# Extra TensorE matmuls after the late count in each step of the sort pass

A Trainium2 kernel in raw Bass, reviewed for correctness before it was run.

## The reference

~~~python
import numpy as np
import jax
import jax.numpy as jnp
def _softmax(x, axis=-1):
    return jax.nn.softmax(x, axis=axis)
def _gelu(x):
    return jax.nn.gelu(x, approximate=True)
def _silu(x):
    return jax.nn.silu(x)
def _sigmoid(x):
    return jax.nn.sigmoid(x)
def _layernorm(x, axis=-1, eps=1e-05):
    m = jnp.mean(x, axis=axis, keepdims=True)
    v = jnp.var(x, axis=axis, keepdims=True)
    return (x - m) / jnp.sqrt(v + eps)
def _scatter_add(tgt, idx, src, axis=0):
    return tgt.at[idx].add(src)
def _segment_sum(src, seg, n):
    return jax.ops.segment_sum(src, seg, n)
kernel_name = 'mk_gnn_resnorm_d4_gnn_r8_561e7b'
def setup_inputs(seed: int=0):
    np.random.seed(seed)
    _w = jnp.asarray
    def _rec_inputs():
        import jax
        import jax.numpy as jnp
        _gk = jax.random.key(seed)
        x = -0.0009044 + 1 * jax.random.normal(jax.random.fold_in(_gk, 1), (12500, 16), jnp.float32)
        _s = jax.random.randint(jax.random.fold_in(_gk, 2), (200000,), 0, 12500, jnp.int32)
        _d = jax.random.randint(jax.random.fold_in(_gk, 3), (200000,), 0, 12500, jnp.int32)
        _loop = jnp.arange(12500, dtype=jnp.int32)
        src = jnp.concatenate([_s, _d, _loop])
        dst = jnp.concatenate([_d, _s, _loop])
        _o = jnp.argsort(dst, stable=True)
        src = src[_o]
        dst = dst[_o]
        edge_attr_16 = -0.00010739 + 0.99994 * jax.random.normal(jax.random.fold_in(_gk, 12), (412500, 16), jnp.float32)
        edge_type_8 = jax.random.randint(jax.random.fold_in(_gk, 14), (412500,), 0, 8, jnp.int32)
        return (x, src, dst, edge_attr_16, edge_type_8)
    x, src, dst, edge_attr_16, edge_type_8 = _rec_inputs()
    def _L0_gnn_setup():
        import jax, jax.numpy as jnp
        import numpy as np
        N_NODES = 12500
        N_EDGES = 125000
        MSG_DIM = 16
        HID_DIM = 16
        N_EDGE_TYPE = 8
        key = jax.random.key(seed)
        ks = jax.random.split(key, 9)
        features = jax.random.normal(ks[0], (N_NODES, HID_DIM), dtype=jnp.float32)
        edge_src = jax.random.randint(ks[1], (N_EDGES,), 0, N_NODES, dtype=jnp.int32)
        edge_dst = jax.random.randint(ks[2], (N_EDGES,), 0, N_NODES, dtype=jnp.int32)
        edge_type = jax.random.randint(ks[3], (N_EDGES,), 0, N_EDGE_TYPE, dtype=jnp.int32)
        edge_emb = jax.random.normal(ks[4], (N_EDGE_TYPE, MSG_DIM * HID_DIM), dtype=jnp.float32) * 0.1
        s = 1.0 / np.sqrt(HID_DIM)
        w_ih = jax.random.uniform(ks[5], (3 * HID_DIM, MSG_DIM), minval=-s, maxval=s, dtype=jnp.float32)
        w_hh = jax.random.uniform(ks[6], (3 * HID_DIM, HID_DIM), minval=-s, maxval=s, dtype=jnp.float32)
        b_ih = jax.random.uniform(ks[7], (3 * HID_DIM,), minval=-s, maxval=s, dtype=jnp.float32)
        b_hh = jax.random.uniform(ks[8], (3 * HID_DIM,), minval=-s, maxval=s, dtype=jnp.float32)
        return {'features': features, 'edge_src': edge_src, 'edge_dst': edge_dst, 'edge_type': edge_type, 'edge_emb': edge_emb, 'w_ih': w_ih, 'w_hh': w_hh, 'b_ih': b_ih, 'b_hh': b_hh}
    _L0_gnn_all = _L0_gnn_setup()
    _L0_gnn_in = {k: v for k, v in _L0_gnn_all.items() if k in ('edge_emb', 'w_ih', 'w_hh', 'b_ih', 'b_hh')}
    del _L0_gnn_all
    def _L1_gnn_setup():
        import jax, jax.numpy as jnp
        import numpy as np
        IN_FEATS = 16
        OUT_FEATS = 16
        EDGE_FEATS = 16
        N_NODES = 6250
        N_EDGES = 100000
        key = jax.random.key(seed)
        k = jax.random.split(key, 7)
        feat = jax.random.normal(k[0], (N_NODES, IN_FEATS), dtype=jnp.float32)
        efeat = jax.random.normal(k[1], (N_EDGES, EDGE_FEATS), dtype=jnp.float32)
        We = jax.random.normal(k[2], (EDGE_FEATS, IN_FEATS * OUT_FEATS), dtype=jnp.float32) * 0.1
        be = jax.random.normal(k[3], (IN_FEATS * OUT_FEATS,), dtype=jnp.float32) * 0.1
        bias = jax.random.normal(k[4], (OUT_FEATS,), dtype=jnp.float32) * 0.1
        src = jax.random.randint(k[5], (N_EDGES,), 0, N_NODES, dtype=jnp.int64 if jax.config.jax_enable_x64 else jnp.int32)
        dst = jnp.sort(jax.random.randint(k[6], (N_EDGES,), 0, N_NODES, dtype=jnp.int64 if jax.config.jax_enable_x64 else jnp.int32))
        return {'feat': feat, 'efeat': efeat, 'We': We, 'be': be, 'bias': bias, 'src': src, 'dst': dst, 'num_nodes': N_NODES}
    _L1_gnn_all = _L1_gnn_setup()
    _L1_gnn_in = {k: v for k, v in _L1_gnn_all.items() if k in ('We', 'be', 'bias')}
    del _L1_gnn_all
    def _L2_gnn_setup():
        import jax, jax.numpy as jnp
        import numpy as np
        NUM_ENTITIES = 12500
        NUM_RELATIONS = 8
        NUM_CLASSES = 16
        HIDDEN = 16
        NUM_EDGES = 400000
        def rgcn_conv(x, src, dst, edge_type, W, root, bias):
            num_nodes = x.shape[0]
            x_src = x[src]
            msg = jnp.zeros((src.shape[0], W.shape[2]), x.dtype)
            for r in range(NUM_RELATIONS):
                msg = msg + jnp.where((edge_type == r)[:, None], x_src @ W[r], jnp.zeros((), x.dtype))
            cnt = jnp.zeros((num_nodes, NUM_RELATIONS), x.dtype).at[dst, edge_type].add(1.0)
            norm = 1.0 / jnp.maximum(cnt[dst, edge_type], 1.0)
            agg = jax.ops.segment_sum(msg * norm[:, None], dst, num_segments=num_nodes)
            return agg + x @ root + bias
        key = jax.random.key(seed)
        ks = jax.random.split(key, 9)
        s = 1.0 / np.sqrt(HIDDEN)
        edge_index = jax.random.randint(ks[0], (2, NUM_EDGES), 0, NUM_ENTITIES, dtype=jnp.int32)
        edge_type = jax.random.randint(ks[1], (NUM_EDGES,), 0, NUM_RELATIONS, dtype=jnp.int32)
        return {'embed': jax.random.normal(ks[2], (NUM_ENTITIES, HIDDEN), jnp.float32), 'W1': jax.random.normal(ks[3], (NUM_RELATIONS, HIDDEN, HIDDEN), jnp.float32) * s, 'root1': jax.random.normal(ks[4], (HIDDEN, HIDDEN), jnp.float32) * s, 'b1': jnp.zeros((HIDDEN,), jnp.float32), 'W2': jax.random.normal(ks[5], (NUM_RELATIONS, HIDDEN, NUM_CLASSES), jnp.float32) * s, 'root2': jax.random.normal(ks[6], (HIDDEN, NUM_CLASSES), jnp.float32) * s, 'b2': jnp.zeros((NUM_CLASSES,), jnp.float32), 'edge_index': edge_index, 'edge_type': edge_type}
    _L2_gnn_all = _L2_gnn_setup()
    _L2_gnn_in = {k: v for k, v in _L2_gnn_all.items() if k in ('W1', 'root1', 'b1', 'W2', 'root2', 'b2')}
    del _L2_gnn_all
    def _L3_gnn_setup():
        import jax, jax.numpy as jnp
        import numpy as np
        STALK_DIM = 16
        N_NODES = 6250
        N_EDGES = 50000
        HIDDEN = 64
        key = jax.random.key(seed)
        k1, k2, k3, k4 = jax.random.split(key, 4)
        d = STALK_DIM
        x = jax.random.normal(k1, (N_NODES, d), dtype=jnp.float32)
        edge_index = jax.random.randint(k2, (2, N_EDGES), 0, N_NODES, dtype=jnp.int64)
        W1 = jax.random.normal(k3, (HIDDEN, 2 * d), dtype=jnp.float32) * (1.0 / np.sqrt(2 * d))
        b1 = jnp.zeros((HIDDEN,), dtype=jnp.float32)
        W2 = jax.random.normal(k4, (d, HIDDEN), dtype=jnp.float32) * (1.0 / np.sqrt(HIDDEN))
        b2 = jnp.zeros((d,), dtype=jnp.float32)
        return {'x': x, 'edge_index': edge_index, 'W1': W1, 'b1': b1, 'W2': W2, 'b2': b2}
    _L3_gnn_all = _L3_gnn_setup()
    _L3_gnn_in = {k: v for k, v in _L3_gnn_all.items() if k in ('W1', 'b1', 'W2', 'b2')}
    del _L3_gnn_all
    return {'x': x, 'src': src, 'dst': dst, 'edge_attr_16': edge_attr_16, 'edge_type_8': edge_type_8, 'L0_gnn_edge_emb': _L0_gnn_in['edge_emb'], 'L0_gnn_w_ih': _L0_gnn_in['w_ih'], 'L0_gnn_w_hh': _L0_gnn_in['w_hh'], 'L0_gnn_b_ih': _L0_gnn_in['b_ih'], 'L0_gnn_b_hh': _L0_gnn_in['b_hh'], 'L1_gnn_We': _L1_gnn_in['We'], 'L1_gnn_be': _L1_gnn_in['be'], 'L1_gnn_bias': _L1_gnn_in['bias'], 'L2_gnn_W1': _L2_gnn_in['W1'], 'L2_gnn_root1': _L2_gnn_in['root1'], 'L2_gnn_b1': _L2_gnn_in['b1'], 'L2_gnn_W2': _L2_gnn_in['W2'], 'L2_gnn_root2': _L2_gnn_in['root2'], 'L2_gnn_b2': _L2_gnn_in['b2'], 'L3_gnn_W1': _L3_gnn_in['W1'], 'L3_gnn_b1': _L3_gnn_in['b1'], 'L3_gnn_W2': _L3_gnn_in['W2'], 'L3_gnn_b2': _L3_gnn_in['b2']}
def reference(x, src, dst, edge_attr_16, edge_type_8, L0_gnn_edge_emb, L0_gnn_w_ih, L0_gnn_w_hh, L0_gnn_b_ih, L0_gnn_b_hh, L1_gnn_We, L1_gnn_be, L1_gnn_bias, L2_gnn_W1, L2_gnn_root1, L2_gnn_b1, L2_gnn_W2, L2_gnn_root2, L2_gnn_b2, L3_gnn_W1, L3_gnn_b1, L3_gnn_W2, L3_gnn_b2):
    import jax
    import jax.numpy as jnp
    def _L0_gnn_ref(features, edge_src, edge_dst, edge_type, edge_emb, w_ih, w_hh, b_ih, b_hh):
        import jax, jax.numpy as jnp
        import numpy as np
        N_NODES = 12500
        N_EDGES = 125000
        MSG_DIM = 16
        HID_DIM = 16
        N_EDGE_TYPE = 8
        n_nodes = features.shape[0]
        A = edge_emb[edge_type].reshape(-1, MSG_DIM, HID_DIM)
        h_src = features[edge_src]
        msg = jnp.einsum('emh,eh->em', A, h_src)
        m = jax.ops.segment_sum(msg, edge_dst, num_segments=n_nodes)
        gi = m @ w_ih.T + b_ih
        gh = features @ w_hh.T + b_hh
        i_r, i_z, i_n = jnp.split(gi, 3, axis=-1)
        h_r, h_z, h_n = jnp.split(gh, 3, axis=-1)
        r = jax.nn.sigmoid(i_r + h_r)
        z = jax.nn.sigmoid(i_z + h_z)
        n = jnp.tanh(i_n + r * h_n)
        h_new = (1.0 - z) * n + z * features
        return h_new
    def _L1_gnn_ref(feat, efeat, We, be, bias, src, dst, num_nodes):
        import jax, jax.numpy as jnp
        import numpy as np
        IN_FEATS = 16
        OUT_FEATS = 16
        EDGE_FEATS = 16
        N_NODES = 6250
        N_EDGES = 100000
        w = (efeat @ We + be).reshape(-1, IN_FEATS, OUT_FEATS)
        m = jnp.einsum('ei,eio->eo', feat[src], w)
        neigh = jax.ops.segment_sum(m, dst, num_segments=num_nodes)
        return neigh + feat + bias
    def _L2_gnn_ref(embed, W1, root1, b1, W2, root2, b2, edge_index, edge_type):
        import jax, jax.numpy as jnp
        import numpy as np
        NUM_ENTITIES = 12500
        NUM_RELATIONS = 8
        NUM_CLASSES = 16
        HIDDEN = 16
        NUM_EDGES = 400000
        def rgcn_conv(x, src, dst, edge_type, W, root, bias):
            num_nodes = x.shape[0]
            x_src = x[src]
            msg = jnp.zeros((src.shape[0], W.shape[2]), x.dtype)
            for r in range(NUM_RELATIONS):
                msg = msg + jnp.where((edge_type == r)[:, None], x_src @ W[r], jnp.zeros((), x.dtype))
            cnt = jnp.zeros((num_nodes, NUM_RELATIONS), x.dtype).at[dst, edge_type].add(1.0)
            norm = 1.0 / jnp.maximum(cnt[dst, edge_type], 1.0)
            agg = jax.ops.segment_sum(msg * norm[:, None], dst, num_segments=num_nodes)
            return agg + x @ root + bias
        src, dst = (edge_index[0], edge_index[1])
        h = rgcn_conv(embed, src, dst, edge_type, W1, root1, b1)
        h = jax.nn.relu(h)
        h = rgcn_conv(h, src, dst, edge_type, W2, root2, b2)
        return jax.nn.log_softmax(h, axis=1)
    def _L3_gnn_ref(x, edge_index, W1, b1, W2, b2):
        import jax, jax.numpy as jnp
        import numpy as np
        STALK_DIM = 16
        N_NODES = 6250
        N_EDGES = 50000
        HIDDEN = 64
        d = x.shape[1]
        n = x.shape[0]
        src, dst = (edge_index[0], edge_index[1])
        xs, xd = (x[src], x[dst])
        def reflection(a, b):
            h = jax.nn.relu(jnp.concatenate([a, b], axis=1) @ W1.T + b1)
            return h @ W2.T + b2
        def householder(v):
            vn = v / jnp.maximum(jnp.linalg.norm(v, axis=1, keepdims=True), 1e-12)
            return jnp.eye(d, dtype=v.dtype)[None] - 2.0 * vn[:, :, None] * vn[:, None, :]
        F_s = householder(reflection(xs, xd))
        F_d = householder(reflection(xd, xs))
        L_sd = -jnp.einsum('eki,ekj->eij', F_s, F_d)
        ones_e = jnp.ones(src.shape[0], dtype=x.dtype)
        deg = jnp.zeros(n, dtype=x.dtype).at[src].add(ones_e).at[dst].add(ones_e)
        deg_inv_sqrt = 1.0 / jnp.sqrt(jnp.maximum(deg, 1e-05))
        coef = deg_inv_sqrt[src] * deg_inv_sqrt[dst]
        msg_s = coef[:, None] * jnp.einsum('eij,ej->ei', L_sd, xd)
        msg_d = coef[:, None] * jnp.einsum('eji,ej->ei', L_sd, xs)
        out = x - jnp.zeros_like(x).at[src].add(msg_s) - jnp.zeros_like(x).at[dst].add(msg_d)
        return jax.nn.relu(out)
    edge_index = jnp.stack([src, dst])
    x = _layernorm(x + _L0_gnn_ref(x, src, dst, edge_type_8, L0_gnn_edge_emb, L0_gnn_w_ih, L0_gnn_w_hh, L0_gnn_b_ih, L0_gnn_b_hh), axis=-1)
    x = _layernorm(x + _L1_gnn_ref(x, edge_attr_16, L1_gnn_We, L1_gnn_be, L1_gnn_bias, src, dst, 12500), axis=-1)
    x = _layernorm(x + _L2_gnn_ref(x, L2_gnn_W1, L2_gnn_root1, L2_gnn_b1, L2_gnn_W2, L2_gnn_root2, L2_gnn_b2, edge_index, edge_type_8), axis=-1)
    x = _layernorm(x + _L3_gnn_ref(x, edge_index, L3_gnn_W1, L3_gnn_b1, L3_gnn_W2, L3_gnn_b2), axis=-1)
    return x
_drawn_inputs = setup_inputs
def setup_inputs(seed=0):
    import zlib
    import numpy as np
    out = dict(_drawn_inputs(seed))
    spreads = {'L2_gnn_b1': (0.0, 0.1),
     'L2_gnn_b2': (0.0, 0.1),
     'L3_gnn_b1': (0.0, 0.399),
     'L3_gnn_b2': (0.0, 0.34)}
    factors = {'L1_gnn_bias': 3.838}
    for name, (base, spread) in spreads.items():
        noise = np.random.default_rng([zlib.crc32(name.encode()), seed]).standard_normal(out[name].shape)
        drawn = base * np.exp(spread * noise) if base else spread * noise
        out[name] = jnp.asarray(drawn.astype(out[name].dtype))
    for name, factor in factors.items():
        out[name] = (out[name] * factor).astype(out[name].dtype)
    return out
~~~

## The kernel before

This version passed the check below.

Parts that the change does not touch are left out, as marked.

~~~python
from contextlib import ExitStack, contextmanager
import concourse.bass as bass
import concourse.mybir as mybir
import numpy as np
F32, I32, BF16 = mybir.dt.float32, mybir.dt.int32, mybir.dt.bfloat16
F16, F8, I16 = mybir.dt.float16, mybir.dt.float8e4, mybir.dt.int16
ALU = mybir.AluOpType
ACT = mybir.ActivationFunctionType
AX = mybir.AxisListType
P = 128
N_NODES = 12500
N_EDGES = 412500
D = 16
TYPES = 8
BLOCKS = -(-N_NODES // P)
NODE_PAD = BLOCKS * P
JUNK = NODE_PAD - 1
LAST_NODES = N_NODES - (BLOCKS - 1) * P
REAL_TILES = -(-N_EDGES // P)
LOAD_GROUPS = -(-REAL_TILES // P)
TILES = LOAD_GROUPS * P
LAST_FULL = N_EDGES // P - (LOAD_GROUPS - 1) * P
LAST_EDGES = N_EDGES % P
G = 4
Q = 4
QUADS = -(-BLOCKS // Q)
C = 5
SPARE = 3
FIFTH = 3277
RING = 8
ATTR_TILES = TILES
GROUP = 320
GROUPS = N_NODES // GROUP
SELF = GROUPS
NT = GROUPS + 1
BATCH = 10
BATCHES = NT // BATCH
SPREAD = 3
HOTS = GROUPS * SPREAD + 1
SLOTS = QUADS * P * NT
TRASH = SLOTS + TILES * P
RW = D + 5
ST_SEL = HOTS * P
ST_KIND = ST_SEL + NT * P
ST_CODE = ST_KIND + NT * 8
ST_SELT = ST_CODE + NT * 4
ST_BYTES = ST_SELT + NT * P
NOWHERE = 1000000.0
ATTR_SHARE = 18
SORT_SHARE = 15
LOCAL = 4095
T_BIG = 4096.0
ONES = 2
XW = D + ONES
AW = D + 1
X3W = 20
HID = 64
EPS = 1e-5
EVEN = "the count is even, and the loop goes by twos"
assert all(n * FIFTH >> 14 == n // C for n in range(TILES + C)) and (TILES + C) * FIFTH < 1 << 24
BOUNDED = "a block's range ends with the last tile, and a step or two of pads follow"
def memory(nc, ctx):
    m = type("Memory", (), {})()
    m.dma_sem = lambda name: ctx.enter_context(nc.semaphore(name))
    sb = lambda name, shape, dt=F32: ctx.enter_context(nc.sbuf_tensor(name, shape, dt))
# ... lines 66 to 70 left out
    m.ident = sb("ident", [P, P])
    m.ident_b = sb("ident_b", [P, P], BF16)
    m.ident_h = sb("ident_h", [P, P], F16)
    m.upper = sb("upper", [P, P])
    m.upper_b = sb("upper_b", [P, P], BF16)
    m.ones_b = sb("ones_b", [P, P], BF16)
    m.lower = sb("lower", [P, P])
# ... lines 78 to 107 left out
def memory_after_sort(nc, ctx, m):
    sb = lambda name, shape, dt=F32: ctx.enter_context(nc.sbuf_tensor(name, shape, dt))
# ... lines 110 to 115 left out
def stage_semaphores(nc, prefix):
    with ExitStack() as ctx:
        used = []
        def sem(name):
            used.append(ctx.enter_context(nc.semaphore(f"{prefix}_{name}")))
# ... lines 121 to 127 left out
def load_and_constants(nc, m, e, a, tables, rec, spills):
    with ExitStack() as ctx:
        sb = lambda name, shape, dt=F32: ctx.enter_context(nc.sbuf_tensor(name, shape, dt))
        pb = lambda name, shape: ctx.enter_context(nc.psum_tensor(name, shape, F32))
# ... lines 132 to 168 left out
        with nc.Block() as block:
# ... lines 170 to 301 left out
            def _(dve):
# ... lines 303 to 329 left out
                dve.wait_ge(consts_made, 4)
                v.tensor_copy(m.ident_b[:, :], m.ident[:, :])
                wide = [P, BLOCKS, LOAD_GROUPS]
                per_tile = lambda t: t[:, :].unsqueeze(1).to_broadcast(wide)
# ... lines 334 to 405 left out
                link(v.tensor_scalar(e.key[:, :], ia, float(P * NT), None, ALU.mult))
                link(v.tensor_tensor(e.key[:, :], e.key[:, :], fa[:, :], ALU.add))
                link(v.tensor_scalar(fa[:, :], e.fields[:, :, 1], float(N_NODES), NOWHERE, ALU.is_ge, ALU.mult))
                link(v.tensor_tensor(e.key[:, :], e.key[:, :], fa[:, :], ALU.add))
                link(v.tensor_copy(m.ident_h[:, :], m.ident[:, :]))
                link(v.tensor_copy(m.upper_b[:, :], m.upper[:, :]))
                v.memset(m.ones_b[:, :], 1.0)
def sort_pass(nc, m, e, attr, rec, lines, stream, tail):
    with ExitStack() as ctx:
        sb = lambda n, shape, dt=F32: ctx.enter_context(nc.sbuf_tensor(f"sort_{n}", shape, dt))
        pb = lambda n, shape: ctx.enter_context(nc.psum_tensor(f"sort_{n}", shape, F32))
        sem = ctx.enter_context(stage_semaphores(nc, "sort"))
        ring = sb("ring", [P, RING, Q, C, RW])
        idx = sb("idx", [P, RING, Q, C], I32)
        keys = sb("keys", [P, RING, Q, C])
        key_bias = sb("key_bias", [P, QUADS, Q])
        hot_all = sb("hot", [P, 2, 2, Q // 2 * (C + 1) * NT], BF16)
        hots_of = hot_all.rearrange("p a w (q c g) -> p a w q c g", q=Q // 2, c=C + 1)
        row_first = sb("row_first", [P, QUADS])
        row = sb("row", [P, NT])
        base = sb("base", [P, Q, NT])
        before = sb("before", [P, Q, C, NT])
        rank, off, inside, here, slot, away, part, whole, over = (
            sb(n, [P, Q, C]) for n in ("rank", "off", "inside", "here", "slot", "away", "part", "whole", "over"))
        late_wide = sb("late", [P, Q * (C + 1)], BF16)
        late_of = late_wide.rearrange("p (q c) -> p q c", q=Q)
        late = late_of[:, :, 0:C]
        late_base = sb("late_base", [P, Q])
        none = sb("none", [P, Q, C], I32)
        trash = sb("trash", [P, Q, C])
        recb = sb("recb", [P, 2, NT, RW])
        cols = sb("cols", [P, 2, 2, 3, NT], F16)
        square = sb("square", [P, 2, NT])
        cols_t = sb("cols_t", [3 * NT, 2, P], F16)
        rows = [sb(f"rows{h}", [3, NT, 2, P], F16) for h in range(2)]
        window = sb("window", [3, SPREAD + 1, P], F16)
        window_bias = sb("window_bias", [P, SPREAD + 1])
        line_at = sb("line_at", [3, SPREAD + 3])
        made = sb("made", [P, 2, ST_BYTES // 2], BF16)
        spill_f = sb("spill_f", [1, Q])
        spill_i = sb("spill_i", [1, Q], I32)
        spill_sum = [sb(f"spill_sum{k}", [1, Q]) for k in range(2)]
        zero_rec = sb("zero_rec", [P, RW])
        ends_room = m.own48.rearrange("p b k f -> p (b k f)").bitcast(F8)
        sources = sb("sources", [P, 2, 2, SORT_SHARE], BF16)
        lo1 = [ends_room[:, h * SORT_SHARE * P:(h + 1) * SORT_SHARE * P].rearrange("p (t n) -> p t n", n=P) for h in range(2)]
        hi_at = 2 * SORT_SHARE * P
        hi1 = [ends_room[:, hi_at + h * SORT_SHARE * BLOCKS:hi_at + (h + 1) * SORT_SHARE * BLOCKS]
               .rearrange("p (t n) -> p t n", n=BLOCKS) for h in range(2)]
        HALF = Q // 2
        ps_count = pb("ps_count", [P, 2, 2, 512])
        ps_sums = ps_count[:, :, :, 0:HALF * (C + 1) * NT].rearrange("p a w (q c g) -> p a w q c g", q=HALF, c=C + 1)
        ps_before = ps_sums[:, :, :, :, 0:C, :]
        ps_total = ps_sums[:, :, :, :, C, :]
        ps_late_all = pb("ps_late", [P, 512])
        ps_cols = ps_late_all[0:3 * NT, P:3 * P].rearrange("p (w n) -> p w n", w=2)
        ps_late_sums = ps_late_all[:, 0:Q * (C + 1)].rearrange("p (q c) -> p q c", q=Q)
        ps_late = ps_late_sums[:, :, 0:C]
        ps_late_total = ps_late_sums[:, :, C]
        ps_rows = pb("ps_rows", [P, 2, 4, P])
        ps_hist = pb("ps_hist", [P, 512])
        hist = ps_hist[:, 0:BLOCKS]
        row_banks = [ps_rows.rearrange("p w k n -> p (w k) n")]
        row_banks += [ps_count[:, a, :, :].rearrange("p w (k n) -> p (w k) n", n=P) for a in range(2)]
        (keys_ready, fields_ready, idx_ready, scattered, hot_made, counted, taken, late_made, late_counted, step,
         rows_ready, rows_taken, codes_made, built, passed, sp_passed, base_made, ring_made, spill_made,
         dve_passed, pe_passed, act_passed, x_made, squares_made, kinds_made, cols_turned, cols_taken, line_made,
         sources_taken, ends_made, ends_summed, hist_done) = (
            sem(n) for n in (
                "keys_ready", "fields_ready", "idx_ready", "scattered", "hot_made", "counted", "taken", "late_made",
                "late_counted", "step", "rows_ready", "rows_taken", "codes_made", "built", "passed", "sp_passed",
                "base_made", "ring_made", "spill_made", "dve_passed", "pe_passed",
                "act_passed", "x_made", "squares_made", "kinds_made", "cols_turned", "cols_taken", "line_made",
                "sources_taken", "ends_made", "ends_summed", "hist_done"))
        landed = [m.dma_sem(f"sort_landed{k}") for k in range(2)]
        attr_in, rec_in, lines_out, stored, wiped = (
            m.dma_sem(f"sort_{n}") for n in ("attr_in", "rec_in", "lines_out", "stored", "wiped"))
        rows_in = [m.dma_sem(f"sort_rows_in{h}") for h in range(2)]
        LINKS = 14
        READY = 5 + 2 * C + Q
        WIDE = 8
        ROW_GROUPS = NT // WIDE
        SEL_T = SPREAD * ROW_GROUPS
        GROUPS_ALL = SEL_T + ROW_GROUPS
        MIDDLE = SPREAD * P // 2
        def quad_range(eng, n):
            i0 = eng.value_load(m.quad_steps[0:1, bass.ds(n, 1)], min_val=0, max_val=1 << 20)
            i1 = eng.value_load(m.quad_steps[0:1, bass.ds(n + 1, 1)], min_val=1, max_val=1 << 20)
            return i0, i1
        def first_tiles(eng, n):
            return [eng.value_load(m.quad_tile0[0:1, bass.ds(n, 1), q:q + 1].squeeze(1), min_val=0, max_val=REAL_TILES - 1)
                    for q in range(Q)]
        def all_steps(eng):
            i0 = eng.value_load(m.quad_steps[0:1, QUADS:QUADS + 1], min_val=1, max_val=1 << 20)
            i1 = eng.value_load(m.quad_steps[0:1, QUADS + 1:QUADS + 2], min_val=RING, max_val=1 << 20)
            return i0, i1
        def tiles(at, n):
            return bass.ds(nc.s_assert_within(at, 0, TILES - n, skip_runtime_bounds_check_because=BOUNDED), n)
        def local(i, i0):
            return nc.s_assert_within(i - i0, 0, TILES // C, skip_runtime_bounds_check_because=BOUNDED) & LOCAL
        def place_of(i):
            return bass.ds(i & (RING - 1), 1)
        def hots(h):
            return made[:, h, :].bitcast(F8)
        def tiles_of(n):
            w, first = n // ROW_GROUPS, WIDE * (n % ROW_GROUPS)
            return w, first, min(WIDE, (GROUPS if 0 < w < SPREAD else NT) - first)
        def row_bank(n):
            return row_banks[n % len(row_banks)]
        with nc.Block() as block:
            @block.sync
            def _(sp):
                edges = attr.rearrange("(t p) f -> p t f", p=P)
                def load_attrs(n):
                    i0, i1 = quad_range(sp, n)
                    t0 = first_tiles(sp, n)
                    with sp.Fori(i0, i1) as i:
                        sp.wait_ge(attr_in, i * (16 * Q))
                        sp.sem_inc(sp_passed, 1)
                        sp.wait_ge(scattered, i + 1)
                        sp.sem_inc(sp_passed, 1)
                        for q in range(Q):
                            sp.dma_start(ring[:, place_of(i), q, :, 0:D].squeeze(1),
                                         edges[:, tiles(t0[q] + local(i, i0) * C, C), :]).then_inc(attr_in, 16)
                def load_records(b, n, q):
                    sp.wait_ge(rec_in, b * 16)
                    sp.sem_inc(sp_passed, 1)
                    sp.wait_ge(built, b + 1)
                    sp.sem_inc(sp_passed, 1)
                    sp.dma_start(recb[:, q & 1, :, :],
                                 rec[q][0:SLOTS, :].rearrange("(n p j) f -> n p j f", p=P, j=NT)
                                 [bass.ds(n, 1), :, :, :].squeeze(0)).then_inc(rec_in, 16)
                def lay_rows(b, h):
                    sp.wait_ge(cols_taken, b + 1)
                    sp.sem_inc(sp_passed, 1)
                    sp.wait_ge(rows_ready, b * GROUPS_ALL + GROUPS_ALL)
                    sp.sem_inc(sp_passed, 1)
                    sp.dma_start(lines[h].rearrange("r j w n -> (r j) w n"), cols_t[:, :, :]).then_inc(lines_out, 16)
                    sp.wait_ge(lines_out, b * 16 + 16)
                    sp.sem_inc(sp_passed, 1)
                    sp.dma_start(rows[h][0:3, :, :, :], lines[h]).then_inc(rows_in[h], 16)
                def store(b, h):
                    sp.wait_ge(built, b + 1 + 2)
                    sp.sem_inc(sp_passed, 1)
                    sp.wait_ge(rows_taken, b * GROUPS_ALL + GROUPS_ALL + 2)
                    sp.sem_inc(sp_passed, 1)
                    sp.wait_ge(stored, b * 32 + 64)
                    sp.sem_inc(sp_passed, 1)
                    sp.dma_start(stream[bass.ds(b, 1), :, :].squeeze(0), made[:, h, 0:ST_CODE // 2]).then_inc(stored, 16)
                    sp.dma_start(tail[bass.ds(b, 1), :, :].squeeze(0), made[:, h, ST_CODE // 2:]).then_inc(stored, 16)
                def move_blocks(n, blocks):
                    _, i1 = quad_range(sp, n)
                    sp.wait_ge(scattered, i1 + RING)
                    sp.sem_inc(sp_passed, 1)
                    load_records(n * Q, n, 0)
                    load_records(n * Q + 1, n, 1)
                    lay_rows(n * Q, 0)
                    for q in range(blocks):
                        if q + 1 < blocks:
                            lay_rows(n * Q + q + 1, (q + 1) & 1)
                        if q + 2 < blocks:
                            load_records(n * Q + q + 2, n, q + 2)
                        store(n * Q + q, q & 1)
                sp.sem_inc(stored, 64)
                sp.wait_ge(ring_made, READY)
                load_attrs(0)
                with sp.Fori(0, QUADS - 1) as n:
                    load_attrs(n + 1)
                    move_blocks(n, Q)
                i0, i1 = all_steps(sp)
                with sp.Fori(i0, i1) as i:
# ... lines 577 to 619 left out
                act.wait_ge(ring_made, READY)
                def make_keys(n, i, tile, t0):
                    for q in range(Q):
                        last = nc.scalar.activation(keys[:, place_of(i), q, :].squeeze(1), e.key[:, tiles(t0[q] + tile, C)],
                                                    ACT.Identity, bias=key_bias[:, bass.ds(n, 1), q:q + 1].squeeze(1))
                    last.then_inc(keys_ready, 1)
                def prepare(n):
                    i0, i1 = quad_range(act, n)
                    t0 = first_tiles(act, n)
                    act.wait_ge(scattered, i0 + 1)
                    if not isinstance(n, int):
                        act.wait_ge(hot_made, i0 + n)
                    make_keys(n, i0, 0, t0)
                    with act.Fori(i0, i1) as i:
                        for q in range(Q):
                            now = tiles(t0[q] + local(i, i0) * C, C)
                            last = nc.scalar.copy(ring[:, place_of(i), q, :, D + 1:D + 5].squeeze(1), e.fields[:, now, :])
                        last.then_inc(fields_ready, 1)
                        act.wait_ge(scattered, i + 2)
                        make_keys(n, i + 1, local(i + 1, i0) * C, t0)
                def pads():
                    i0, i1 = all_steps(act)
                    with act.Fori(i0, i1) as i:
                        act.wait_ge(scattered, i + 1)
                        nc.scalar.copy(ring[:, place_of(i), 0, :, D + 1:D + 5].squeeze(1), e.fields[:, 0:C, :]).then_inc(fields_ready, 1)
                def take_cols(b):
                    act.wait_ge(cols_turned, b + 3)
                    act.wait_ge(lines_out, b * 16)
                    nc.scalar.copy(cols_t[:, :, :], ps_cols).then_inc(cols_taken, 1)
                def take_rows(b, h):
                    act.wait_ge(stored, b * 32 + 32)
                    act.sem_inc(act_passed, 1)
                    now = hots(h)
                    by_window = now[:, 0:GROUPS * SPREAD * P].rearrange("p (j k n) -> p j k n", k=SPREAD, n=P)
                    for n in range(GROUPS_ALL):
                        w, first, count = tiles_of(n)
                        act.wait_ge(rows_ready, b * GROUPS_ALL + (n + 1 + 2 * GROUPS_ALL))
                        act.sem_inc(act_passed, 1)
                        if n < SEL_T and first + count == NT:
                            nc.scalar.activation(now[:, (HOTS - 1) * P:HOTS * P], row_bank(n)[:, count - 1, :], ACT.Relu,
                                                 bias=window_bias[:, w:w + 1], saturate=False)
                            count -= 1
                        if n < SEL_T:
                            out = by_window[:, first:first + count, w, :]
                        else:
                            at = ST_SELT + first * P
                            out = now[:, at:at + WIDE * P].rearrange("p (k n) -> p k n", n=P)
                        nc.scalar.activation(out, row_bank(n)[:, 0:count, :], ACT.Relu, bias=window_bias[:, w:w + 1],
                                             saturate=False).then_inc(rows_taken, 1)
                prepare(0)
                with act.Fori(0, QUADS - 1) as n:
                    prepare(n + 1)
                    take_cols(n * Q)
                    for q in range(Q):
                        if q + 1 < Q:
                            take_cols(n * Q + q + 1)
                        take_rows(n * Q + q, q & 1)
                pads()
                take_cols((QUADS - 1) * Q)
                for b in range((QUADS - 1) * Q, BLOCKS):
                    if b + 1 < BLOCKS:
                        take_cols(b + 1)
                    take_rows(b, b & 1)
            @block.tensor
            def _(pe):
                mm = nc.tensor.matmul
                def count(a):
                    now = bass.ds(a & 1, 1)
                    pe.wait_ge(hot_made, a + 1)
                    pe.wait_ge(taken, a + 1)
                    for w in range(2):
                        mm(ps_count[:, now, w, 0:HALF * (C + 1) * NT].squeeze(1), m.upper_b[:, :],
                           hot_all[:, now, w, :].squeeze(1), start=True, stop=False, skip_group_check=True)
                        for d in range(1, C + 1):
                            last = mm(ps_sums[:, now, w, :, d:C + 1, :].squeeze(1), m.ones_b[:, :],
                                      hots_of[:, now, w, :, 0:C + 1 - d, :].squeeze(1), start=False, stop=d == C,
                                      skip_group_check=True)
                    last.then_inc(counted, 1)
                def count_late(i):
                    pe.wait_ge(late_made, i + 1)
                    mm(ps_late_all[:, 0:Q * (C + 1)], m.upper_b[:, :], late_wide[:, :], start=True, stop=False, skip_group_check=True)
                    for d in range(1, C + 1):
                        last = mm(ps_late_sums[:, :, d:C + 1], m.ones_b[:, :], late_of[:, :, 0:C + 1 - d], start=False,
                                  stop=d == C, skip_group_check=True)
                    last.then_inc(late_counted, 1)
                def one_quad(n, b):
                    i0, i1 = quad_range(pe, n)
                    pe.wait_ge(rows_taken, b * GROUPS_ALL + 2)
                    count(i0 + n)
                    with pe.Fori(i0, i1) as i:
                        count(i + n + 1)
                        count_late(i)
                def turn_cols(b, h):
                    pe.wait_ge(codes_made, b + 1)
                    pe.wait_ge(cols_taken, b)
                    for what in range(2):
                        last = mm(ps_cols[:, what, :], cols[:, h, what, :, :].rearrange("p r j -> p (r j)"), m.ident_h[:, :],
                                  start=True, stop=True, skip_group_check=True)
                    last.then_inc(cols_turned, 1)
                def spread(b, h, turns):
                    pe.wait_ge(rows_in[h], turns * 16 + 16)
                    pe.sem_inc(pe_passed, 1)
                    for n in range(GROUPS_ALL):
                        w, first, count = tiles_of(n)
                        what = int(w >= SPREAD)
                        pe.wait_ge(rows_taken, b * GROUPS_ALL + max(n - len(row_banks) + 3, 2))
                        for k in range(0, count, 4):
                            end = min(count, k + 4)
                            last = mm(row_bank(n)[:, k:end, :], window[:, w, :], rows[h][:, first + k:first + end, what, :],
                                      start=True, stop=True)
                        last.then_inc(rows_ready, 1)
                def count_sources(b, h):
                    pe.wait_ge(ends_made, b + 1)
                    pe.sem_inc(pe_passed, 1)
                    for n in range(SORT_SHARE):
                        last = mm(hist, lo1[h][:, n, :], hi1[h][:, n, :], start=False, stop=False, skip_group_check=True)
                    last.then_inc(ends_summed, 1)
                pe.wait_ge(ring_made, READY)
                mm(hist, m.zeros[:, 0:P], m.zeros[:, 0:BLOCKS], start=True, stop=False, skip_group_check=True)
                pe.sem_inc(ends_summed, 2)
                pe.sem_inc(cols_turned, 2)
                pe.sem_inc(rows_ready, 2 * GROUPS_ALL)
                one_quad(0, 0)
                with pe.Fori(0, QUADS - 1) as n:
                    one_quad(n + 1, n * Q)
                    turn_cols(n * Q, 0)
                    for q in range(Q):
                        if q + 1 < Q:
                            turn_cols(n * Q + q + 1, (q + 1) & 1)
                        spread(n * Q + q, q & 1, n * (Q // 2) + (q >> 1))
                        count_sources(n * Q + q, q & 1)
                turn_cols((QUADS - 1) * Q, 0)
                for b in range((QUADS - 1) * Q, BLOCKS):
                    if b + 1 < BLOCKS:
                        turn_cols(b + 1, (b + 1) & 1)
                    spread(b, b & 1, b >> 1)
                    count_sources(b, b & 1)
                mm(hist, m.zeros[:, 0:P], m.zeros[:, 0:BLOCKS], start=False, stop=True, skip_group_check=True)\
                    .then_inc(hist_done, 1)
            @block.vector
            def _(dve):
                v = nc.vector
                v.memset(hot_all[:, :, :, :], 0.0)
                v.memset(late_wide[:, :], 0.0)
                v.memset(ring[:, :, :, :, :], 1.0).then_inc(ring_made, 1)
                v.memset(late_base[:, :], float(SLOTS)).then_inc(ring_made, 1)
                v.memset(zero_rec[:, :], 0.0).then_inc(ring_made, 1)
                for c in range(C):
                    spare = SPARE - 1 if c == C - 1 else c & 1
                    for made_of in (trash, none):
                        v.tensor_scalar(made_of[:, :, c], m.trash_row[:, :].to_broadcast([P, Q]), float(spare * P), None,
                                        ALU.add).then_inc(ring_made, 1)
                v.tensor_scalar(row_first[:, :], m.first[:, 0:QUADS], float(NT), None, ALU.mult).then_inc(ring_made, 1)
                for q in range(Q):
                    v.tensor_scalar(key_bias[:, :, q], m.minus_first[:, 0:QUADS], 3.0 * NT, -float(q * P * NT), ALU.mult, ALU.add)\
                        .then_inc(ring_made, 1)
                laid = [0]
                def link(ins):
                    laid[0] += 1
                    ins.then_inc(line_made, 1)
                    dve.wait_ge(line_made, laid[0])
                starts = [1.0 - MIDDLE + w * P for w in range(SPREAD)] + [0.0]
                for w, start in enumerate(starts):
                    v.tensor_scalar(line_at[:, w:w + 1], m.ident[0:3, 2:3], 2.0 * start, None, ALU.mult)
                    link(v.tensor_scalar(window_bias[:, w:w + 1], m.node[:, 0:1], start, None, ALU.add))
                link(v.tensor_tensor(window_bias[:, :], window_bias[:, :], window_bias[:, :], ALU.mult))
                v.tensor_scalar(window_bias[:, :], window_bias[:, :], -1.0, 1.0, ALU.mult, ALU.add)
                v.tensor_scalar(line_at[:, SPREAD + 2:SPREAD + 3], m.ident[0:3, 2:3], 2.0, None, ALU.mult)
                link(v.tensor_tensor(line_at[:, SPREAD + 1:SPREAD + 2], m.ident[0:3, 0:1], m.ident[0:3, 1:2], ALU.add))
                link(v.tensor_tensor(line_at[:, 0:SPREAD + 1], line_at[:, 0:SPREAD + 1],
                                     line_at[:, SPREAD + 1:SPREAD + 2].to_broadcast([3, SPREAD + 1]), ALU.subtract))
# ... lines 791 to 956 left out
def spill_pass(nc, m, name, rec, table, sums, wide, by_attr):
    cols = wide * D + (0 if by_attr else TYPES)
    with ExitStack() as ctx:
        sb = lambda n, shape, dt=F32: ctx.enter_context(nc.sbuf_tensor(f"{name}_{n}", shape, dt))
        pb = lambda n, shape: ctx.enter_context(nc.psum_tensor(f"{name}_{n}", shape, F32))
# ... lines 962 to 1057 left out
def kind_pass(nc, m, name, stream, spilled, layer, by_count=None, count=False, weights=(), width=D):
# ... lines 1059 to 1061 left out
    with ExitStack() as ctx:
        sb = lambda n, shape, dt=F32: ctx.enter_context(nc.sbuf_tensor(f"{name}_{n}", shape, dt))
        pb = lambda n, shape: ctx.enter_context(nc.psum_tensor(f"{name}_{n}", shape, F32))
# ... lines 1065 to 1277 left out
def attr_pass(nc, m, name, stream, rec, spilled, weights):
# ... lines 1279 to 1281 left out
    with ExitStack() as ctx:
        sb = lambda n, shape, dt=F32: ctx.enter_context(nc.sbuf_tensor(f"{name}_{n}", shape, dt))
        pb = lambda n, shape: ctx.enter_context(nc.psum_tensor(f"{name}_{n}", shape, F32))
# ... lines 1285 to 1313 left out
        with nc.Block() as block:
# ... lines 1315 to 1348 left out
            def _(pe):
                mm = nc.tensor.matmul
                def histogram(b, h):
                    pe.wait_ge(hist_made, b + 3)
                    for n in range(share):
                        last = mm(hist[:, :], ends1[h][:, n, BLOCKS:], ends1[h][:, n, 0:BLOCKS], start=False, stop=False,
                                  skip_group_check=True)
                    last.then_inc(hist_summed, 1)
                def gather(b, q, h):
# ... lines 1358 to 1391 left out
                pe.sem_inc(added, 2)
                mm(hist[:, :], m.zeros[:, 0:P], m.zeros[:, 0:BLOCKS], start=True, stop=False, skip_group_check=True)
                pe.wait_ge(st_in[0], 32)
                gather(0, 0, 0)
# ... lines 1396 to 1412 left out
                mm(hist[:, :], m.zeros[:, 0:P], m.zeros[:, 0:BLOCKS], start=False, stop=True,
                   skip_group_check=True).then_inc(multiplied, 1)
            @block.scalar
            def _(act):
# ... lines 1417 to 1490 left out
def split_pass(nc, m, name, first=False):
    with ExitStack() as ctx:
        sem = ctx.enter_context(stage_semaphores(nc, name))
        rest = ctx.enter_context(nc.sbuf_tensor(f"{name}_rest", [P, BLOCKS, D], F32))
# ... lines 1495 to 1510 left out
def node_pass(nc, m, name, body, table_out=None):
    with ExitStack() as ctx:
        sb = lambda n, shape, dt=F32: ctx.enter_context(nc.sbuf_tensor(f"{name}_{n}", shape, dt))
# ... lines 1514 to 1556 left out
def relu_pass(nc, m, table_out):
    h_ready, h_out = m.dma_sem("h_ready"), m.dma_sem("h_out")
    with nc.sbuf_tensor("h_keep", [P, BLOCKS, D], F32) as keep, nc.Block() as block:
# ... lines 1560 to 1570 left out
def degree_pass(nc, m, table3):
    with ExitStack() as ctx:
# ... lines 1573 to 1575 left out
        t = ctx.enter_context(nc.sbuf_tensor("degree_t", [P, BLOCKS], F32))
# ... lines 1577 to 1599 left out
def spill_sheaf_pass(nc, m, rec, table, sums):
    with ExitStack() as ctx:
        sb = lambda n, shape, dt=F32: ctx.enter_context(nc.sbuf_tensor(f"x4_{n}", shape, dt))
        pb = lambda n, shape: ctx.enter_context(nc.psum_tensor(f"x4_{n}", shape, F32))
# ... lines 1604 to 1636 left out
        LINKS = 17
# ... lines 1638 to 1754 left out
def slot_sheaf_pass(nc, m, stream, tail):
    K3 = 3 * (D + 1)
    BT = 8
    NB = NT // BT
    SUB = 4
    NS = NT // SUB
    SET = (0, 1, 2, 0, 1)
    with ExitStack() as ctx:
        sb = lambda n, shape, dt=F32: ctx.enter_context(nc.sbuf_tensor(f"sheaf_{n}", shape, dt))
        pb = lambda n, shape: ctx.enter_context(nc.psum_tensor(f"sheaf_{n}", shape, F32))
# ... lines 1765 to 1812 left out
        LINKS = 10
        PARTS = 17
# ... lines 1815 to 1820 left out
        with nc.Block() as block:
# ... lines 1822 to 1935 left out
            def _(pe):
                mm = nc.tensor.matmul
                def turn(s_all, s):
# ... lines 1939 to 1943 left out
                    mm(ps_xt[0:2 * K3, :], own_side[:, 0:2 * K3], hots(by_dst[q])[:, first * P:(first + SUB) * P],
                       start=True, stop=False, skip_group_check=True)
                    for k in range(SUB):
                        j = s * SUB + k
                        spread = SPREAD if j < GROUPS else 1
                        for c in range(spread):
                            at = (first + k) * SPREAD + c
                            rows = own[:, (5 * j >> 1) + c, :] if j < GROUPS else own_side[:, K3:3 * K3]
                            last = mm(ps_xt[0:2 * K3, k * P:(k + 1) * P], rows, now[:, at * P:(at + 1) * P], start=False,
                                      stop=c == spread - 1, skip_group_check=True)
                    last.then_inc(turned, 1)
                def hidden(s_all, k):
# ... lines 1956 to 1967 left out
                def reflect(s_all, s, n):
                    pe.wait_ge(hid_ready, s_all + 1)
                    if not s & 1:
                        pe.wait_ge(v_taken, n)
                        mm(ps_v, m.ones_b[0:3, :], bias8[0:3, :, :].rearrange("p k c -> p (k c)"), start=True, stop=False,
                           skip_group_check=True)
                    for c in range(SUB):
                        at = ((s & 1) * SUB + c) * 2 * D
                        last = mm(ps_v[:, at:at + 2 * D], hid[s & 1][:, c * P:(c + 1) * P], m.w3v[:, :], start=False, stop=True,
                                  skip_group_check=True)
                    last.then_inc(hid_read, 1)
                def scatter(n, q, b):
# ... lines 1980 to 1982 left out
                    if q == 0:
                        pe.wait_ge(finished, b + 1)
                        mm(acc_bank[:, 0:6 * D], m.zeros[:, 0:P], m.zeros[:, 0:6 * D], start=True, stop=False,
                           skip_group_check=True)
                    pe.sem_inc(pe_passed, 1)
                    parts, now_t = msg3[SET[q]], hot_t[SET[q]]
                    for c in range(BT):
                        j = q * BT + c
                        mm(acc, now[:, c * P:(c + 1) * P], parts[:, :, c, 0, :], start=False, stop=False,
                           skip_group_check=True)
                        if j == SELF:
                            last = mm(acc, now[:, c * P:(c + 1) * P], parts[:, :, c, 0, :], start=False,
                                      stop=True, skip_group_check=True)
                        else:
                            for r in range(SPREAD):
                                for p in range(3):
                                    last = mm(src_sums((5 * j >> 1) + r), now_t[:, c, r * P:(r + 1) * P],
                                              parts[:, p, c, 1, :], start=False, stop=False, skip_group_check=True)
                    last.then_inc(summed, 1)
                def all_sums(start):
                    for n, bank in enumerate(by_src + [acc_bank]):
                        for c in range(2):
                            last = mm(bank[:, c * 256:(c + 1) * 256], m.zeros[:, 0:P], m.zeros[:, 0:256], start=start, stop=not start,
                                      skip_group_check=True)
                    last.then_inc(closed, 1)
                pe.sem_inc(xt_read, 2)
# ... lines 2009 to 2159 left out
def last_nodes(nc, m, sums, out):
    with ExitStack() as ctx:
        part = [ctx.enter_context(nc.sbuf_tensor(f"part{k}", [P, BLOCKS, D], F32)) for k in range(2)]
# ... lines 2163 to 2221 left out
def gnn_kernel(nc, a, out):
    dram = lambda name, shape, dt=F32: nc.dram_tensor(name, shape, dt, kind="Internal").ap()
# ... lines 2224 to 2231 left out
    with ExitStack() as ctx:
        m = memory(nc, ctx)
        with ExitStack() as edges:
            e = type("EdgeKeys", (), {})()
            e.key = edges.enter_context(nc.sbuf_tensor("key", [P, TILES], F32))
            e.fields = edges.enter_context(nc.sbuf_tensor("fields", [P, TILES, 4], I16))
# ... lines 2238 to 2260 left out
def kernel(**inputs):
# ... lines 2262 to 2276 left out
    for n, value in host.items():
        arrays[f"in_{n}"] = value
        a[n] = nc.dram_tensor(f"in_{n}", value.shape, mybir.dt.from_np(value.dtype), kind="ExternalInput").ap()
    out = nc.dram_tensor("out_nodes", (N_NODES, D), F32, kind="ExternalOutput").ap()
# ... lines 2281 to 2284 left out
~~~

## The change

The sort pass leaves TensorE short of work between one step's counts and the next, so its clock can fall back to the cold rate. The change adds `PUSH = 12` matmuls of 128 columns after each step's late count to keep the array busy. They multiply two constants already in SBUF, `m.upper_b` and `m.ident_b`, and write to columns of `ps_late_all` that hold no results. Nothing reads the product, and no semaphore count changes.

~~~diff
--- before.py
+++ after.py
@@ -487,8 +487,9 @@
         ROW_GROUPS = NT // WIDE
         SEL_T = SPREAD * ROW_GROUPS
         GROUPS_ALL = SEL_T + ROW_GROUPS
         MIDDLE = SPREAD * P // 2
+        PUSH = 12
         def quad_range(eng, n):
             i0 = eng.value_load(m.quad_steps[0:1, bass.ds(n, 1)], min_val=0, max_val=1 << 20)
             i1 = eng.value_load(m.quad_steps[0:1, bass.ds(n + 1, 1)], min_val=1, max_val=1 << 20)
             return i0, i1
@@ -701,8 +702,10 @@
                     for d in range(1, C + 1):
                         last = mm(ps_late_sums[:, :, d:C + 1], m.ones_b[:, :], late_of[:, :, 0:C + 1 - d], start=False,
                                   stop=d == C, skip_group_check=True)
                     last.then_inc(late_counted, 1)
+                    for _ in range(PUSH):
+                        mm(ps_late_all[:, 3 * P:4 * P], m.upper_b[:, :], m.ident_b[:, :], start=True, stop=True, skip_group_check=True)
                 def one_quad(n, b):
                     i0, i1 = quad_range(pe, n)
                     pe.wait_ge(rows_taken, b * GROUPS_ALL + 2)
                     count(i0 + n)
~~~

## The check

The check is the build for the chip, then a run in the instruction-level simulator with its race detector on. The run must end, and the outputs must be finite and agree with the reference within bounds. The ways it can end:

A. it passes
B. a data race: two accesses to the same memory (SBUF, PSUM or DRAM) that nothing orders, a PSUM bank conflict among them
C. a semaphore race: a wait that different increments can meet, or an increment or clear that is not ordered with a wait and can change what the wait sees
D. deadlock or hang: instructions wait on each other for ever, whether the build finds the cycle, the simulator stops, or the run times out
E. NaN or inf turns up in an output or on the way
F. wrong values: finite, but they differ from the reference by more than the check allows
G. a read of memory that was never written or still holds another tile's data, or an access out of bounds
H. the build refuses the kernel: no space, an operand or instruction that the hardware rules do not allow, or a check of the builder such as low-precision accumulation
I. the chip stops the program with an error

## The review, before the run

**PSUM bank of `ps_late_all` (highest risk).** `pb("ps_late", [P, 512])` is 512 fp32 per partition, exactly one 2 KiB bank. It now has three uses:
- Columns 0:24 hold the late sums, since Q*(C+1) = 24.
- Columns 128:384 hold `ps_cols`, on 3*NT = 120 partitions.
- Columns 384:512 receive the new matmuls.

No byte is shared, but the bank and all four quadrants are.

The late sums are handed over by `last.then_inc(late_counted, 1)` on the last accumulating matmul. From that moment VectorE, whose code is mostly left out, may read `ps_late` and `ps_late_total`. The new loop follows that increment directly, with no wait: `mm(ps_late_all[:, 3 * P:4 * P], ..., start=True, stop=True, ...)`. TensorE therefore writes the bank on 128 partitions exactly when VectorE is released to read it.

No semaphore orders the pair. The increment precedes all twelve matmuls, and nothing VectorE signals after its read is awaited before them. TensorE's next wait is in `count(i + n + 1)`, after the loop.

At 128 columns, twelve matmuls last about 1.3 µs cold or 0.67 µs warm, so real overlap is likely too. The Trainium skill's PSUM page says a TensorE write and a VectorE read in one bank and quadrant collide even at disjoint columns. The hardware raises an error instead of arbitrating.

Before the change the handover was clean. After `late_counted`, TensorE left this bank alone until `late_made` allowed the next `count_late`, or `codes_made` allowed `turn_cols`. The exposure begins with the first `count_late` of quad 0 and recurs every step.

No free bank was available. `ps_count` takes 4, `ps_late` 1, `ps_rows` 2 and `ps_hist` 1, which is all 8.

**Written bits.** `start=True` clears the bits of the whole bank but not its data. The late group is complete by then, and the next `count_late` and both `turn_cols` matmuls begin with `start=True`. No open accumulation is lost. `hist`, which does stay open across the pass, is in another bank. Values are safe.

**ScalarE reading `ps_cols`.** `take_cols` waits for `cols_turned`, which TensorE raises after the preceding pushes. The next quad's `count_late` runs only after `pe.wait_ge(rows_taken, b * GROUPS_ALL + 2)`. ScalarE copies a block's columns before taking its rows, so this pair is ordered.

**Semaphores.** The new matmuls neither wait nor increment. `late_counted` still rises once per step and `counted` once per count. No cycle is added; TensorE only reaches the next count later.

**Operands.** `m.upper_b` and `m.ident_b` are [128, 128] bf16, filled in `load_and_constants` before this block. Output is 128×128 fp32 inside one bank. Shapes, dtypes and bounds are legal.

**Same-engine overwrites.** The twelve matmuls write one address range repeatedly, but TensorE completes matmuls in order. Nothing reads those columns in the lines shown.

**Numerics and time.** The products are finite and unused. A couple of thousand extra matmuls over the pass should not cause a timeout.

**Least trust.** The first push after `last.then_inc(late_counted, 1)`, against VectorE's read of the late sums. The remaining doubt is whether the detector judges PSUM by bank or by byte; by byte, the columns are disjoint and the version would pass. A VectorE signal after the late read, awaited before the loop, would order the pair. So would a target bank that no other engine reads at that time.

Chances: A 22%, B 71%, C 1%, D 1%, E 1%, F 1%, G 1%, H 1%, I 1%.

Forecast: B.

## The result

The version failed with a data race.

~~~text
PsumBankConflict: PSUM bank conflict (core 0): DVE READ(sort_ps_late) and the earlier PE WRITE(sort_ps_late) both use PSUM bank 4, partitions 0-31, and nothing orders them: the earlier instruction is PE instruction #127 and engine DVE is only synchronized with PE instructions through #115. Two engines may not access one 2048-byte PSUM bank within the same 32-partition quadrant at the same time, reads included and whether or not their bytes overlap (here partitions 0-127 on PE and 0-127 on DVE): the bank is one single-ported RAM per partition and the hardware does not arbitrate. On trn2 the NEFF runs to completion and NRT reports TRAINIUM_NC_ERROR_TYPE_PSUM_COLLISION (NRT_EXEC_COMPLETED_WITH_ERR, code 1004), a colliding read can return corrupted data and a colliding Activation or DVE write is mostly dropped; measured for every pairing of a PE write, an Activation read or write and a DVE read or write in one block, clean across quadrants and across banks. Order the two with a semaphore wait, or put them on different banks. (neuron-cc's scheduler fences such pairs, in a pass concourse does not run; Tile serializes the accesses to each PSUM bank.)
Prior Instruction I-3308 :  PE Matmult out=[dt.float32@sort_ps_late_set+384:[[512, 128], [1, 128]]] in=[dt.bfloat16@ident_b_set:[[128, 128], [1, 128]], dt.bfloat16@upper_b_set:[[128, 128], [1, 128]]] start_tensor_calc=True stop_tensor_calc=True tile_size=(128, 128) tile_position=(0, 0) 
Current Instruction I-4447 : DVE TensorTensor wait:S[sort_late_counted]>=R[DVE_tmp_4369] out=[dt.float32@sort_over_set:[[20, 128], [1, 20]]] in=[dt.float32@sort_ps_late_set:[[512, 128], [6, 4], [1, 5]], dt.float32@sort_late_base_set:[[4, 128], [1, 4], [0, 5]]] op=AluOpType.add  update:S[sort_step]++1
~~~

## The repair

A later version passed the same check. Against the failing version:

~~~diff
--- before.py
+++ after.py
@@ -698,19 +698,19 @@
                     last.then_inc(counted, 1)
                 def count_late(i):
                     pe.wait_ge(late_made, i + 1)
                     mm(ps_late_all[:, 0:Q * (C + 1)], m.upper_b[:, :], late_wide[:, :], start=True, stop=False, skip_group_check=True)
                     for d in range(1, C + 1):
                         last = mm(ps_late_sums[:, :, d:C + 1], m.ones_b[:, :], late_of[:, :, 0:C + 1 - d], start=False,
                                   stop=d == C, skip_group_check=True)
                     last.then_inc(late_counted, 1)
                     for _ in range(PUSH):
-                        mm(ps_late_all[:, 3 * P:4 * P], m.upper_b[:, :], m.ident_b[:, :], start=True, stop=True, skip_group_check=True)
+                        mm(ps_rows[:, 1, 3, :], m.upper_b[:, :], m.ident_b[:, :], start=True, stop=True, skip_group_check=True)
                 def one_quad(n, b):
                     i0, i1 = quad_range(pe, n)
                     pe.wait_ge(rows_taken, b * GROUPS_ALL + 2)
                     count(i0 + n)
                     with pe.Fori(i0, i1) as i:
                         count(i + n + 1)
                         count_late(i)
                 def turn_cols(b, h):
                     pe.wait_ge(codes_made, b + 1)
~~~

## Why

**The fault.** Two lines in `count_late` stand in this order on TensorE:

`last.then_inc(late_counted, 1)`
`for _ in range(PUSH):` with `mm(ps_late_all[:, 3 * P:4 * P], m.upper_b[:, :], m.ident_b[:, :], start=True, stop=True, skip_group_check=True)`

The first line tells VectorE that the late sums are ready. The second writes the same PSUM bank twelve more times. `ps_late_all` is `pb("ps_late", [P, 512])`, 512 fp32 per partition, which is exactly one 2 KiB bank. The late sums are in columns 0:24 and the new product in columns 384:512, so no byte is shared. Bank and quadrants are.

The tool names both parties. The write is a Matmult to `sort_ps_late_set+384`, and 384 is `3 * P`. The read is a VectorE TensorTensor over `[6, 4], [1, 5]`, which is the shape of `ps_late`: four groups of six columns, the first five of each. It adds `late_base` into `over`, and it waits on `S[sort_late_counted]`.

VectorE is "only synchronized with PE instructions through #115", and the conflicting write is #127. The difference is 12, the value of `PUSH`. If the numbers run on without a gap, #115 is the `last` that carries the increment and #127 is the twelfth push. The increment can vouch for nothing after #115. VectorE is thus released while up to twelve writes to the bank are still to come, and no wait on VectorE's read stands before them.

The version before had no TensorE write to this bank between the handover and the next `pe.wait_ge(late_made, i + 1)` or `pe.wait_ge(codes_made, b + 1)`. It passed.

**The repair.** One line changes. The product now goes to `ps_rows[:, 1, 3, :]`. `ps_rows` is `[P, 2, 4, P]`, so index 1 is its second bank. After `late_counted`, TensorE no longer touches the bank of the late sums until its next `late_made` or `codes_made` wait, so the pair in the report no longer exists. This is a cure and not a silenced check.

The new target must be idle while the pushes run, and the lines shown support that:
- ScalarE reads `ps_rows` as `row_bank(n)` in `take_rows`. Before any push of a quad, `one_quad` executes `pe.wait_ge(rows_taken, b * GROUPS_ALL + 2)`. The constant 2 must come from an initial increment in lines left out; without one, `one_quad(0, 0)` could not start. Taking that increment as 2, all rows of earlier blocks have been taken.
- The next rows are written by `spread`, on TensorE itself and later in its program. ScalarE reads them only after `rows_ready`.
- `spread` uses `start=True, stop=True` on every matmul, so neither the pushed values nor the bits they leave behind survive into a row. `hist`, the group that stays open, has its own bank.

`PUSH = 12`, the operands and the flags are unchanged, so neither the number of pushes nor what they multiply was at fault.

**Not settled.** Without a count of TensorE's instructions in the lines left out, the numbers do not say exactly which step the report comes from. VectorE's code is left out, so that it never reads `ps_rows` at a bad time rests on the accepted run. Whether the pushes help the clock is not shown. A wait before the loop on a VectorE signal raised after its reads of the late sums should also order the pair, but could stall TensorE; not run.

## On a chip

Yes, it could do harm. The Trainium skill's PSUM page says that a TensorE write and a VectorE read that use one bank and quadrant at the same time, even at disjoint columns, raise `PSUM_COLLISION` (status 1004), and that colliding readers mostly get wrong data, less of it for smaller reads. The pushes last about 0.7 to 1.3 µs right after VectorE is released, so overlap is likely, though no chip run is shown.

## The review in hindsight

The review was right, in letter and in cause. The deciding step was to read the new loop against the line just above it: "The increment precedes all twelve matmuls, and nothing VectorE signals after its read is awaited before them." It had counted `ps_late` as exactly one bank and did not let the disjoint columns close the question. The report says the same, with the difference between #115 and #127 matching the twelve pushes.

The one doubt it kept open, bank or byte, is settled by the tool's words "whether or not their bytes overlap". It also named "a target bank that no other engine reads at that time" as a way out, which is the way the repair took. It did not say which bank that could be. `row_banks` and the `rows_taken` wait in `one_quad` would have pointed to `ps_rows`, which no engine uses during the counts as far as the lines shown go. No wrong step is found in the places it closed as safe.

## What to carry to other kernels

When filler or warm-up matmuls are added, treat their output as a real PSUM write: list every engine that may read or write that bank in the same quadrants at that time, whatever the columns. A semaphore increment on a matmul covers that matmul and the matmuls before it, so work placed after it on TensorE is unordered against the consumer it releases unless another wait orders the two. Unused columns of a bank are not free space while another engine reads or writes the same quadrants of that bank.
